# A change to a kernel

A Trainium2 kernel in raw Bass. Each change is traced through the code before it is run; then its result is given, and at the end why.

## The inputs

From the reference program:

~~~python
kernel_name = 'mk_macaron_d1_jaxref_r4_28c420'
~~~

The reference program's inputs, by name, type and shape:

~~~text
L0_attn_x: float32 [1, 4096, 256]
L0_attn_Wk: float32 [256, 256]
L0_attn_Wq: float32 [256, 256]
L0_attn_Wv: float32 [256, 256]
L0_attn_Wo: float32 [256, 256]
L0_attn_bo: float32 [256]
L0_attn_kln_g: float32 [16]
L0_attn_kln_b: float32 [16]
L0_attn_qln_g: float32 [16]
L0_attn_qln_b: float32 [16]
L0_ffn_base_W: float32 [256, 256]
L0_ffn_base_b: float32 [256]
L0_ffn_shared_A: float32 [16, 256]
L0_ffn_shared_B: float32 [256, 16]
L0_ffn_routed_A: float32 [6, 16, 256]
L0_ffn_routed_B: float32 [6, 256, 16]
L0_ffn_router_W: float32 [6, 256]
L0_ffn_router_b: float32 [6]
~~~

## The kernel

This version passes the check below. Parts that the changes do not touch are left out, as marked.

~~~python
import concourse.bass as bass
from concourse import mybir
from contextlib import ExitStack
F32 = mybir.dt.float32
F32R = mybir.dt.float32r
BF16 = mybir.dt.bfloat16
I32 = mybir.dt.int32
ALU = mybir.AluOpType
ACTF = mybir.ActivationFunctionType
AX = mybir.AxisListType
class Program:
    def __init__(self, nc, ctx):
        self.nc, self.ctx = nc, ctx
        self.queues = {"pe": [], "dve": [], "act": [], "pool": [], "sp": []}
        self.sems, self.counts, self.owner = {}, {}, {}
        self.waited = {e: {} for e in self.queues}
    def bump(self, name, by, eng):
        if name not in self.sems:
            self.sems[name] = self.ctx.enter_context(self.nc.semaphore(name))
            self.counts[name] = 0
            self.owner[name] = eng
        assert self.owner[name] == eng, name
        self.counts[name] += by
        return (name, self.counts[name])
    def wait(self, eng, *marks):
        for mark in marks:
            if mark is None:
                continue
            name, value = mark
            if self.waited[eng].get(name, 0) >= value:
                continue
            self.waited[eng][name] = value
            sem = self.sems[name]
            self.queues[eng].append(lambda e, sem=sem, value=value: e.wait_ge(sem, value))
    def do(self, eng, issue, after=(), says=None, by=1):
        self.wait(eng, *after)
        if says is None:
            self.queues[eng].append(issue)
            return None
        mark = self.bump(says, by, eng)
        sem = self.sems[says]
        self.queues[eng].append(lambda e: issue(e).then_inc(sem, by))
        return mark
    def dma(self, eng, out, in_, says, after=()):
        return self.do(eng, lambda e: e.dma_start(out, in_), after, says, 16)
    def only_if_zero(self, eng, flag):
        self.queues[eng].append(("if_zero", flag))
        self.saved = dict(self.saved) if hasattr(self, "saved") else {}
        self.saved[eng] = dict(self.waited[eng])
    def end_if(self, eng):
        self.queues[eng].append(("end", None))
        self.waited[eng] = self.saved[eng]
    def emit(self, eng, e):
        guard = None
        for item in self.queues[eng]:
            if isinstance(item, tuple):
                if item[0] == "if_zero":
                    flag = e.value_load(item[1], min_val=0, max_val=1)
                    guard = e.If(flag == 0)
                    guard.__enter__()
                else:
                    guard.__exit__(None, None, None)
            else:
                item(e)
def build(nc, ap, out, always_general=False):
    T, D = 4096, 256
    P = 128
    NT = T // P
    NH, HS = 16, 16
    NE, R = 6, 16
    NR = (NE + 1) * R
    NA = NR + NE
    EPS = 1e-5
    GT = 4
    CH = 512
    NC = T // CH
    TC = CH // P
    PARTS = 3
    Q_PARTS = [0, 0, 1, 1, 0, 2]
    K_PARTS = [0, 1, 0, 1, 2, 0]
    KR = len(Q_PARTS) * HS
    KS = KR + PARTS
    VO = HS
    VL = HS + 1
    VW = PARTS * VL
    UB = 3
    UW = UB * CH
    NEG = -1e30
    SAFE = 60.0
    SCALE = float(D) ** -0.25
    ctx = ExitStack()
    with ctx:
        pr = Program(nc, ctx)
        def sb(name, shape, dt=F32):
            return ctx.enter_context(nc.sbuf_tensor(name, shape, dt))
        def dram(name, shape, dt):
            return nc.dram_tensor(name, shape, dt, kind="Internal").ap()
        parts_d = dram("parts_d", [PARTS, 4, P, T], BF16)
        shift_d = dram("shift_d", [NH, PARTS, T], BF16)
        x = sb("x", [P, NT, D])
        wide = sb("wide", [P, 2, T])
        xnT = wide
        wide_b = wide[:, :, :].rearrange("p a t -> p (a t)").bitcast(BF16)
        ops = wide_b.rearrange("p (s a t) -> p s a t", s=2, a=2)
        ring = sb("ring", [P, 3 * UW])
        probs = ring[:, 0:3 * UW].rearrange("p (s c) -> p s c", s=3)
        rest = sb("rest", [P, 3, UW], BF16)
        HB = 120
        h_all = ring[:, 0:NT * HB].rearrange("p (n c) -> p n c", n=NT)
        big = sb("big", [P, NT * NH * VL])
        o_all = big[:, :].rearrange("p (n h c) -> p n h c", n=NT, h=NH)
        stage = big[:, 0:2 * PARTS * 4 * CH // 2].bitcast(BF16).rearrange(
            "p (s r b t) -> p s r b t", s=2, r=PARTS, b=4)
        vhi_f = sb("vhi", [P, NT * NH * VW], BF16)
        vhi = vhi_f[:, :].rearrange("p (n h c) -> p n h c", n=NT, h=NH)
        ident = sb("ident", [P, P])
# ... lines 117 to 125 left out
        WB = 2 * PARTS * 4 * CH // 2
        qkT = big[:, WB:WB + 4 * D].rearrange("p (a d) -> p a d", a=2)
        vT = big[:, WB + 4 * D:WB + 6 * D].rearrange("p (a d) -> p a d", a=2)
# ... lines 129 to 131 left out
        bo = sb("bo", [P, D])
        gb = sb("gb", [P, 4])
        gbr = sb("gbr", [1, 4, HS])
        bound = sb("bound", [1, 16])
        flag = sb("flag", [1, 1], I32)
        st = sb("st", [P, NT, 6])
        mv = sb("mv", [P, NT, 2])
        rstd = sb("rstd", [P, NT])
        mix = sb("mix", [P, 2 * D + 2 * GT * NE * NE])
        xn = mix[:, 0:2 * D].rearrange("p (s d) -> p s d", s=2)
        gt, eq = (mix[:, 2 * D + i * GT * NE * NE:2 * D + (i + 1) * GT * NE * NE].rearrange(
            "p (n e f) -> p n e f", n=GT, e=NE) for i in range(2))
        lg = sb("lg", [P, GT, NE])
        ex = sb("ex", [P, GT, NE])
        r3 = sb("r3", [P, 4, GT])
        rank = sb("rank", [P, GT, NE])
        wt = sb("wt", [P, NT, NE + 1])
        hw = sb("hw", [P, 2, NR + 1])
        hT = sb("hT", [NR + 1, 2, P])
        sq = ring[:, 0:2 * CH].rearrange("p (s c) -> p s c", s=2)
        qn = ring[:, 2 * CH:4 * CH].rearrange("p (s c) -> p s c", s=2)
        qT = ring[:, 4 * CH:6 * CH].rearrange("p (s c) -> p s c", s=2)
        qr = ring[:, 6 * CH:8 * CH].rearrange("p (s c) -> p s c", s=2)
        vr = ring[:, 8 * CH:9 * CH].rearrange("p (s c) -> p s c", s=2)
        ss = sb("ss", [P, 2, 2 * NH])
        den = sb("den", [P, NT, NH])
# ... lines 158 to 163 left out
        mT = sb("mT", [PARTS * NT, P], BF16)
        ps = ctx.enter_context(nc.psum_tensor("ps", [P, 8 * CH], F32))
        def bank(b, n=1):
            return ps[:, b * CH:(b + n) * CH]
        bank_free = [None] * 8
        def mm(o, lhsT, rhs, start, stop, after=(), says=None):
            return pr.do("pe", lambda e: e.matmul(o, lhsT, rhs, start=start, stop=stop, skip_group_check=True), after, says)
        def tr(o, in_, idn, after=(), says=None):
            return pr.do("pe", lambda e: e.transpose(o, in_, idn), after, says)
        def act(o, in_, f, after=(), says=None, bias=0.0, scale=1.0):
            if f == ACTF.Copy:
                return pr.do("act", lambda e: e.activation(o, in_, f), after, says)
            return pr.do("act", lambda e: e.activation(o, in_, f, bias=bias, scale=scale), after, says)
        def tt(eng, o, a, b, op, after=(), says=None):
            return pr.do(eng, lambda e: e.tensor_tensor(o, a, b, op), after, says)
        def tsc(eng, o, a, s1, s2, op0, op1, after=(), says=None):
            if s2 is None:
                return pr.do(eng, lambda e: e.tensor_scalar(o, a, s1, None, op0), after, says)
            return pr.do(eng, lambda e: e.tensor_scalar(o, a, s1, s2, op0, op1), after, says)
        def stt(o, a, s, b, op0, op1, after=(), says=None):
            return pr.do("dve", lambda e: e.scalar_tensor_tensor(out=o, in0=a, scalar=s, in1=b, op0=op0, op1=op1), after, says)
        def red(o, a, op, after=(), says=None, absolute=False):
            if absolute:
                return pr.do("dve", lambda e: e.tensor_reduce(o, a, AX.X, op, apply_absolute_value=True), after, says)
            return pr.do("dve", lambda e: e.tensor_reduce(o, a, AX.X, op), after, says)
        def recip(o, a, after=(), says=None):
            return pr.do("dve", lambda e: e.reciprocal(o, a), after, says)
        def copy(eng, o, a, after=(), says=None):
            return pr.do(eng, lambda e: e.tensor_copy(o, a), after, says)
        def memset(eng, o, v, after=(), says=None):
            return pr.do(eng, lambda e: e.memset(o, v), after, says)
        def select(o, pattern, cm, base, op, fill, after=(), says=None):
            return pr.do("pool", lambda e: e.affine_select(out=o, in_=o, compare_op=op, fill=fill, base=base,
                                                           pattern=pattern, channel_multiplier=cm), after, says)
# ... lines 198 to 210 left out
        const_ok = memset("pool", mT[:, :], 0.0, says="const")
        x_v = ap["x"][0].rearrange("(n p) d -> p n d", p=P)
        LT = 4
# ... lines 214 to 217 left out
        A_RAW, B_RAW = 1, 2
# ... lines 219 to 221 left out
        raw_b = wraw[:, B_RAW, :, 0:NR]
        pr.dma("act", raw_a[0:R, :], ap["shared_A"], "w_a")
        pr.dma("act", raw_a[R:NR, :], ap["routed_A"].rearrange("e r d -> (e r) d"), "w_a")
        w_a = pr.dma("act", raw_a[NR:NA, :], ap["router_W"], "w_a")
        pr.dma("act", raw_b[:, :, 0:R], ap["shared_B"].rearrange("(b p) r -> p b r", p=P), "w_b")
        for e_ in range(NE):
            w_b = pr.dma("act", raw_b[:, :, R + e_ * R:R + (e_ + 1) * R],
                         ap["routed_B"][e_].rearrange("(b p) r -> p b r", p=P), "w_b")
        w_bias = pr.dma("act", bT[NR:NR + 1, :], ap["base_b"].rearrange("(a n) -> a n", a=1), "w_bias")
        pr.dma("act", rb[:, :], ap["router_b"].partition_broadcast(P), "w_vec")
        w_vec = pr.dma("act", bo[:, :], ap["bo"].partition_broadcast(P), "w_vec")
        for i, name in enumerate(["qln_g", "qln_b", "kln_g", "kln_b"]):
            for h in range(P // HS):
                pr.dma("sp", gb[h * HS:(h + 1) * HS, i:i + 1], ap[name].rearrange("(a n) -> a n", n=1), "gb_in")
            gb_in = pr.dma("sp", gbr[:, i, :], ap[name].rearrange("(a n) -> a n", a=1), "gb_in")
        shift_zero = None
        for h in range(NH):
            shift_zero = pr.dma("sp", shift_d[h].rearrange("r (n t) -> (r n) t", t=P), mT[:, :], "shift_in", [const_ok])
        sc = pr.do("dve", lambda e: e.tensor_scalar_mul(gb[:, :], gb[:, :], SCALE), [gb_in], "bnd")
        red(bound[:, 0:4].unsqueeze(2), gbr[:, :, :], ALU.max, [gb_in], "bnd", absolute=True)
        b1 = red(bound[:, 0:4].unsqueeze(2), gbr[:, :, :], ALU.max, [("bnd", pr.counts["bnd"])], "bnd", absolute=True)
        b2 = tt("dve", gbr[:, :, :], gbr[:, :, :], gbr[:, :, :], ALU.mult, [b1], "bnd")
        b3 = red(bound[:, 4:8].unsqueeze(2), gbr[:, :, :], ALU.add, [b2], "bnd")
        b4 = act(bound[:, 8:12], bound[:, 4:8], ACTF.Sqrt, [b3], "bnd_sqrt")
        bv = bound[:, :].rearrange("a (k b c) -> a k b c", k=4, c=2)
        b5 = stt(bound[:, 12:14], bv[:, 0, :, 0], float(HS) ** 0.5, bv[:, 2, :, 1], ALU.mult, ALU.add, [b4], "bnd")
        b6 = tt("dve", bound[:, 14:15], bound[:, 12:13], bound[:, 13:14], ALU.mult, [b5], "bnd")
        limit = -1.0 if always_general else SAFE
        b7 = tsc("dve", bound[:, 15:16], bound[:, 14:15], SCALE * SCALE, limit, ALU.mult, ALU.is_le, [b6], "bnd")
        flag_ok = copy("dve", flag[:, :], bound[:, 15:16], [b7], "bnd")
        bank_turn = [0]
        def transpose_in(dst, src, rows, after, n_cols=P):
            b = bank_turn[0] % 4
            bank_turn[0] += 1
            t = tr(bank(b)[0:n_cols, 0:rows], src, ident[0:rows, 0:rows], list(after) + [bank_free[b]], "w_tr")
            bank_free[b] = copy("dve", dst, bank(b)[0:n_cols, 0:rows], [t], "w_cp")
            return bank_free[b]
        for ob in range(2):
            for ib in range(2):
                transpose_in(baseT[:, ib, ob * P:(ob + 1) * P], wraw[:, 0, ob, ib * P:(ib + 1) * P], P, [w_base, const_ok])
        for ib in range(2):
            transpose_in(aT[:, ib, :], raw_a[0:NA, ib * P:(ib + 1) * P], NA, [w_a])
        for ob in range(2):
            ffn_w = transpose_in(bT[0:NR, ob * P:(ob + 1) * P], raw_b[:, ob, :], P, [w_b], NR)
        pe_done = ("w_tr", pr.counts["w_tr"])
        def load_weight(slot, name, free, reload):
            return pr.dma("act", wraw[:, slot, :, :], half(ap[name]), f"w_in_{name}", [free])
        wq_in = load_weight(0, "Wq", pe_done, True)
        wk_in = load_weight(1, "Wk", pe_done, True)
        wv_in = load_weight(2, "Wv", pe_done, True)
        def attention_weights():
            for slot, dst, off, ready in ((0, qkT, 0, wq_in), (1, qkT, D, wk_in), (2, vT, 0, wv_in)):
                for ob in range(2):
                    for ib in range(2):
                        m = transpose_in(dst[:, ib, off + ob * P:off + (ob + 1) * P],
                                         wraw[:, slot, ob, ib * P:(ib + 1) * P], P, [ready])
            used = ("w_tr", pr.counts["w_tr"])
            wo_in = load_weight(0, "Wo", used, True)
            for ob in range(2):
                for ib in range(2):
                    m = transpose_in(woT[:, ib, ob * P:(ob + 1) * P], wraw[:, 0, ob, ib * P:(ib + 1) * P], P, [wo_in])
            a1 = red(wmean[:, :, :].rearrange("p a (h c) -> p (a h) c", c=1), qkT[:, :, :].rearrange("p a (h c) -> p (a h) c", c=HS), ALU.add, [m], "w_mean")
            a2 = pr.do("dve", lambda e: e.tensor_scalar_mul(wmean[:, :, :], wmean[:, :, :], 1.0 / HS), [a1], "w_mean")
            for ib in range(2):
                a3 = tt("dve", qkT[:, ib, :].rearrange("p (h c) -> p h c", c=HS), qkT[:, ib, :].rearrange("p (h c) -> p h c", c=HS),
                        wmean[:, ib, :].unsqueeze(2).broadcast_to([P, 2 * NH, HS]), ALU.subtract, [a2], "w_mean")
            return a3
        def skewed(items, stages):
            for t in range(len(items) + len(stages) - 1):
                for k in reversed(range(len(stages))):
                    if 0 <= t - k < len(items):
                        stages[k](items[t - k])
                yield
        def together(*streams):
            streams = [q for q in streams if q is not None]
            while streams:
                for q in list(streams):
                    try:
                        next(q)
                    except StopIteration:
                        streams.remove(q)
        NG = NT // GT
        group = lambda g: list(range(g * GT, (g + 1) * GT))
        rstd_ok = {}
        def stats(g, ready):
            n0, n1 = g * GT, (g + 1) * GT
            for n in range(n0, n1):
                s = pr.do("dve", lambda e, n=n: e.bn_stats(st[:, n, :], x[:, n, :]), [ready(n)], "ln_st")
                yield
            for n in range(n0, n1):
                s2 = pr.do("dve", lambda e, n=n: e.bn_aggr(mv[:, n, :], st[:, n, :]), [s], "ln_st")
            s3 = act(rstd[:, n0:n1], mv[:, n0:n1, 1], ACTF.Sqrt, [s2], "ln_sqrt", bias=eps[:, :])
            yield
            rstd_ok[g] = recip(rstd[:, n0:n1], rstd[:, n0:n1], [s3], "ln_r")
        xn_free = [None, None]
        xn_ok, xnT_ok = {}, {}
        def scale_tile(n):
            s = n % 2
            xn_ok[n] = tsc("dve", xn[:, s, :], x[:, n, :], mv[:, n, 0:1], rstd[:, n:n + 1], ALU.subtract, ALU.mult,
                           [rstd_ok[n // GT], xn_free[s]], "xn")
        def turn_tile(n):
            s = n % 2
            for ib in range(2):
                t = tr(bank(s)[:, ib * P:(ib + 1) * P], xn[:, s, ib * P:(ib + 1) * P], ident[:, :], [xn_ok[n], bank_free[s]], "xn_tr")
            xn_free[s] = t
            xnT_ok[n] = bank_free[s] = act(xnT[:, :, n * P:(n + 1) * P], bank(s)[:, 0:2 * P].rearrange("p (a t) -> p a t", a=2),
                                           ACTF.Copy, [t], "xnT")
        out_v = out[0].rearrange("(n p) d -> p n d", p=P)
        def feed_forward(ready, after_weights, final, before=None):
            done = {}
            h_ok, wts, hw_ok, hT_ok = {}, {}, {}, {}
            hw_free, hT_free = [None, None], [None, None]
            def inner_a(n):
                for ib in range(2):
                    m = mm(bank(2)[:, 0:NA], xnT[:, ib, n * P:(n + 1) * P], aT[:, ib, :], ib == 0, ib == 1,
                           [xnT_ok[n], after_weights, bank_free[2]], "ff_a")
                h_ok[n] = bank_free[2] = act(h_all[:, n, 0:NA], bank(2)[:, 0:NA], ACTF.Copy, [m], "ff_h")
# ... lines 339 to 367 left out
            def weigh(n):
                s = n % 2
                hw_ok[n] = tt("dve", hw[:, s, 0:NR].rearrange("p (e r) -> p e r", r=R), h_all[:, n, 0:NR].rearrange("p (e r) -> p e r", r=R),
                              wt[:, n, :].unsqueeze(2).broadcast_to([P, NE + 1, R]), ALU.mult, [wts[n // GT], hw_free[s]], "ff_w")
            def turn_inner(n):
                s = n % 2
                hw_free[s] = t = tr(bank(3)[0:NR + 1, 0:P], hw[:, s, :], ident[:, :], [hw_ok[n], bank_free[3]], "ff_tr")
                hT_ok[n] = bank_free[3] = act(hT[:, s, :], bank(3)[0:NR + 1, 0:P], ACTF.Copy, [t, hT_free[s]], "ff_hT")
            def outer(n):
                s = n % 2
                b = 4 + s
                mm(bank(b)[:, 0:D], xnT[:, 0, n * P:(n + 1) * P], baseT[:, 0, :], True, False, [bank_free[b]])
                mm(bank(b)[:, 0:D], xnT[:, 1, n * P:(n + 1) * P], baseT[:, 1, :], False, False)
                m = hT_free[s] = mm(bank(b)[:, 0:D], hT[:, s, :], bT[:, :], False, True, [hT_ok[n], w_bias], "ff_o")
                done[n] = bank_free[b] = stt(x[:, n, :], bank(b)[:, 0:D], 0.5, x[:, n, :], ALU.mult, ALU.add, [m], "ff_x")
                if final and n % 2 == 1:
                    pr.dma("sp", out_v[:, n - 1:n + 1, :], x[:, n - 1:n + 1, :], "out", [done[n]])
            lag = 0 if before is None else 1
            for t in range(NG + 3 + lag):
                part = lambda g, make: make(g) if 0 <= g < NG else None
                together(part(t - 3 - lag, lambda g: skewed(group(g), [weigh, turn_inner, outer])),
                         part(t - 2 - lag, route),
                         part(t - 1 - lag, lambda g: skewed(group(g), [scale_tile, turn_tile, inner_a])),
                         part(t - lag, lambda g: stats(g, ready)),
                         part(t, before) if before is not None else None)
            return done
        x1 = feed_forward(lambda n: x_in[n // LT], ffn_w, False)
        w_centred = attention_weights()
        weights_used = ("w_tr", pr.counts["w_tr"])
        memset("pool", vhi[:, :, :, VO:VO + 1], 1.0, [weights_used], "v_ones")
        for r_ in range(1, PARTS):
            v_ones = memset("pool", vhi[:, :, :, r_ * VL + HS:(r_ + 1) * VL], 0.0, [], "v_ones")
        stage_free = [None, None]
        sq_f, qn_f, qT_f, qr_f, vr_f, ss_f = ([None, None] for _ in range(6))
        ss_ok, qn_ok, qT_ok, qr_ok, vr_ok = {}, {}, {}, {}, {}
        heads = lambda t_: t_.rearrange("p (h c) -> p h c", c=HS)
        def project_qkv(n):
            s = n % 2
            b = 2 + s
            for ib in range(2):
                m = mm(bank(b), xnT[:, ib, n * P:(n + 1) * P], qkT[:, ib, :], ib == 0, ib == 1, [xnT_ok[n], w_centred, bank_free[b]], "qk")
            for ib in range(2):
                mv_ = mm(bank(4 + s)[:, 0:D], xnT[:, ib, n * P:(n + 1) * P], vT[:, ib, :], ib == 0, ib == 1, [bank_free[4 + s]], "v")
            a = act(sq[:, s, :], bank(b), ACTF.Square, [m, sq_f[s]], "qk_sq")
            ss_ok[n] = sq_f[s] = red(ss[:, s, :].unsqueeze(2), heads(sq[:, s, :]), ALU.add, [a, ss_f[s]], "qk_ss")
            v0 = heads(bank(4 + s)[:, 0:D])
            a = act(vhi[:, n, :, 0:HS], v0, ACTF.Copy, [mv_, v_ones], "vcut_a")
            vr_ok[n] = bank_free[4 + s] = tt("dve", heads(vr[:, s, :]), v0, vhi[:, n, :, 0:HS], ALU.subtract, [a, vr_f[s]], "vcut_d")
        def scale_heads(n):
            s = n % 2
            b = 2 + s
            a = act(ss[:, s, :], ss[:, s, :], ACTF.Sqrt, [ss_ok[n]], "qk_rt", bias=eps[:, :], scale=1.0 / HS)
            a = recip(ss[:, s, :], ss[:, s, :], [a], "qk_ss")
            qn_ok[n] = bank_free[b] = ss_f[s] = tt("dve", heads(qn[:, s, :]), heads(bank(b)), ss[:, s, :].unsqueeze(2).broadcast_to([P, 2 * NH, HS]),
                                                   ALU.mult, [a, qn_f[s]], "qk_n")
        def turn_heads(n):
            s = n % 2
            b = 6 + s
            for k in range(4):
                t = tr(bank(b)[:, k * P:(k + 1) * P], qn[:, s, k * P:(k + 1) * P], ident[:, :], [qn_ok[n], bank_free[b]], "qk_tr")
            qn_f[s] = t
            tsc("dve", qT[:, s, 0:2 * P], bank(b)[:, 0:2 * P], gb[:, 0:1], gb[:, 1:2], ALU.mult, ALU.add, [t, qT_f[s], sc], "qk_T")
            qT_ok[n] = bank_free[b] = tsc("dve", qT[:, s, 2 * P:], bank(b)[:, 2 * P:], gb[:, 2:3], gb[:, 3:4], ALU.mult, ALU.add, [t], "qk_T")
            a = act(vhi[:, n, :, VL:VL + HS], heads(vr[:, s, :]), ACTF.Copy, [vr_ok[n]], "vcut_a")
            vr_f[s] = tt("pool", vhi[:, n, :, 2 * VL:2 * VL + HS], heads(vr[:, s, :]), vhi[:, n, :, VL:VL + HS], ALU.subtract, [a], "vcut_p")
        def staged(n, i):
            return stage[:, (n // TC) % 2, i, :, (n % TC) * P:(n % TC + 1) * P]
        def cut_first(n):
            s = n % 2
            full = qT[:, s, :].rearrange("p (b t) -> p b t", b=4)
            left = qr[:, s, :].rearrange("p (b t) -> p b t", b=4)
            a = act(staged(n, 0), full, ACTF.Copy, [qT_ok[n], stage_free[(n // TC) % 2]], "cut_a")
            qr_ok[n] = qT_f[s] = tt("pool", left, full, staged(n, 0), ALU.subtract, [a, qr_f[s]], "cut_p")
        def cut_rest(n):
            s, sg = n % 2, (n // TC) % 2
            left = qr[:, s, :].rearrange("p (b t) -> p b t", b=4)
            a = act(staged(n, 1), left, ACTF.Copy, [qr_ok[n]], "cut_a")
            a = qr_f[s] = tt("pool", staged(n, 2), left, staged(n, 1), ALU.subtract, [a], "cut_p")
            if n % TC == TC - 1:
                c0 = (n // TC) * CH
                for i in range(PARTS):
                    stage_free[sg] = pr.dma("sp", parts_d[i, :, :, c0:c0 + CH].rearrange("b p t -> p b t"), stage[:, sg, i, :, :],
                                            f"parts{sg}", [a])
        qkv = skewed(list(range(NT)), [scale_tile, turn_tile, project_qkv, scale_heads, turn_heads, cut_first, cut_rest])
        def all_stats():
            for g in range(1, NG):
                for _ in stats(g, lambda n: x1[n]):
                    yield
        for _ in stats(0, lambda n: x1[n]):
            pass
        ahead = all_stats()
        for _ in range(3):
            next(ahead)
        together(ahead, ahead, qkv)
        a = ("vcut_p", pr.counts["vcut_p"])
        v_done = a
        x2_ready = [pr.do("pool", lambda e, n=n: e.tensor_tensor(x[:, n, :], x[:, n, :], bo[:, :], ALU.add), [x1[n], rstd_ok[NG - 1], w_vec, xn_free[0], xn_free[1]], "x_bo") for n in range(NT)]
        prep_pe = [("qk", pr.counts["qk"]), ("v", pr.counts["v"])]
        parts_all = [stage_free[0], stage_free[1]]
        def load_operands(h, slot, rows, sem, after):
            blk, row = h // 8, (h % 8) * HS
            for i, (a_, b_) in enumerate(zip(Q_PARTS, K_PARTS)):
                pr.dma("sp", ops[i * HS:(i + 1) * HS, slot, 0, :], parts_d[a_, blk, row:row + HS, :], sem, after)
                mk = pr.dma("sp", ops[i * HS:(i + 1) * HS, slot, 1, :], parts_d[b_, 2 + blk, row:row + HS, :], sem, after)
            if rows == KS:
                mk = pr.dma("sp", ops[KR:KS, slot, 0, :], shift_d[h], sem, after)
            return mk
        engines = ["pe", "dve", "sp"]
        for e_ in engines:
            pr.wait(e_, flag_ok)
            pr.only_if_zero(e_, flag[0:1, 0:1])
        slot_free = [None, None]
        reg_free = [[bank_free[i] for i in range(4)], [bank_free[i] for i in range(4, 8)]]
        turn = 0
        mT_free = shift_zero
        mp_free = None
        for h in range(NH):
            s = h % 2
            ready = load_operands(h, s, KR, f"gen_in{s}", parts_all + prep_pe + [slot_free[s]])
            last = None
            for n in range(NT):
                width = (n + 1) * P
                for k, j0 in enumerate(range(0, width, 4 * CH)):
                    w = min(4 * CH, width - j0)
                    region = bank(4 * (turn % 2), 4)
                    for c0 in range(0, w, CH):
                        cw = min(CH, w - c0)
                        diag = j0 + c0 + cw == width
                        m = mm(region[:, c0:c0 + cw], ops[0:KR, s, 0, n * P:(n + 1) * P], ops[0:KR, s, 1, j0 + c0:j0 + c0 + cw],
                               True, not diag, [ready] + reg_free[turn % 2], None if diag else "gen_mm")
                        if diag:
                            m = mm(region[:, c0 + cw - P:c0 + cw], identb[:, :], maskN[:, :], False, True, [], "gen_mm")
# ... lines 500 to 507 left out
            a = copy("dve", mparts[:, 0, :], mres[:, 0, :], [a], "gen_v")
            a = tt("dve", mres[:, 1, :], mres[:, 0, :], mparts[:, 0, :], ALU.subtract, [a], "gen_v")
            a = copy("dve", mparts[:, 1, :], mres[:, 1, :], [a], "gen_v")
            a = tt("dve", mparts[:, 2, :], mres[:, 1, :], mparts[:, 1, :], ALU.subtract, [a], "gen_v")
            mp_free = a
            b = 4 * (turn % 2)
            t = tr(bank(b)[0:PARTS * NT, 0:P // 2].bitcast(BF16), mparts[:, :, :].rearrange("p r n -> p (r n)"), identb[:, :],
                   [a] + reg_free[turn % 2], "gen_tr")
            a = copy("dve", mT[:, :], bank(b)[0:PARTS * NT, 0:P // 2].bitcast(BF16), [t, mT_free], "gen_v")
            reg_free[turn % 2] = [a]
            turn += 1
            mT_free = pr.dma("sp", shift_d[h].rearrange("r (n t) -> (r n) t", t=P), mT[:, :], "gen_out", [a])
        pr.wait("sp", mT_free)
        pr.wait("pe", *reg_free[0], *reg_free[1])
        gen_last_mm = None
        for e_ in engines:
            pr.end_if(e_)
        units, banks = [], []
        chunk_last = {}
        for h in range(NH):
            for c in range(NC):
                base = TC * c
                rows = [[(j, 0, CH, 0)] for j in range(base + 1)]
                rows.append([(base + 1, P, CH - P, 0), (base + 3, 3 * P, P, CH - P)])
                rows.append([(base + 2, 2 * P, 2 * P, 0)])
                for r_ in rows:
                    banks.append([(h, c) + q for q in r_])
        for i in range(0, len(banks), UB):
            units.append([(q[:5] + (k * CH + q[5],)) for k, bk in enumerate(banks[i:i + UB]) for q in bk])
        seq_last = {}
        for u, un in enumerate(units):
            for i, q in enumerate(un):
                seq_last[(q[0], q[1])] = (u, i)
        ones_rows = memset("dve", ops[KR:KS, :, 1, :], 1.0, [("xnT", pr.counts["xnT"])] + prep_pe, "ones")
        op_ready = {}
        op_free = [prep_pe, prep_pe]
        def fetch(h):
            op_ready[h] = load_operands(h, h % 2, KS, f"op_in{h % 2}", parts_all + [shift_zero] + list(op_free[h % 2]))
        for h in range(2):
            fetch(h)
        unit_free = [[bank_free[i] for i in range(3)], [bank_free[i] for i in range(3, 6)]]
        acc_free = [bank_free[6], bank_free[7]]
        s_done, e_done, r_done, pv_done = {}, {}, {}, {}
        fetched = 2
        probs_h = ring[:, 0:3 * UW].bitcast(BF16).rearrange("p (s c two) -> p s c two", s=3, two=2)
        def scores(u):
            for i, (h, c, j, c0, w, col) in enumerate(units[u]):
                o = bank(3 * (u % 2), UB)[:, col:col + w]
                diag = j >= TC * c
                last_in = i == len(units[u]) - 1
                q0 = c * CH + c0
                m = mm(o, ops[0:KS, h % 2, 1, j * P:(j + 1) * P], ops[0:KS, h % 2, 0, q0:q0 + w],
                       col % CH == 0, not diag, [op_ready[h], ones_rows] + unit_free[u % 2], None if diag or not last_in else "s")
                if diag:
                    m = mm(o[:, 0:P], identb[:, :], maskT[:, :], False, True, [], "s" if last_in else None)
            s_done[u] = m
        def segments(u):
            segs = []
            for (_, _, _, _, w, col) in units[u]:
                if segs and segs[-1][1] == col:
                    segs[-1][1] = col + w
                else:
                    segs.append([col, col + w])
            return segs
        def exps(u):
            for a, b in segments(u):
                e_done[u] = act(probs[:, u % 3, a:b], bank(3 * (u % 2), UB)[:, a:b], ACTF.Exp,
                                [s_done[u], pv_done.get(u - 3)], "exp")
            unit_free[u % 2] = [e_done[u]]
        def rests(u):
            for a, b in segments(u):
                r_done[u] = tt("dve", rest[:, u % 3, a:b], probs[:, u % 3, a:b], probs_h[:, u % 3, a:b, 1], ALU.subtract,
                               [e_done[u], pv_done.get(u - 3)], "rest")
        n_chunk = [0]
        chunk_of = {}
        pending = []
        def finish_chunk(h, c, acc, complete):
            parts = bank(6 + acc)[:, 0:TC * VW].rearrange("p (k r c) -> p k c r", k=TC, r=PARTS)
            acc_free[acc] = pr.do("dve", lambda e: e.tensor_reduce(
                o_all[:, TC * c:TC * (c + 1), h, :].unsqueeze(3), parts, AX.X, ALU.add), [complete], "o_cp")
        def values(u):
            for i, (h, c, j, c0, w, col) in enumerate(units[u]):
                first = j == 0
                if first:
                    chunk_of[(h, c)] = n_chunk[0] % 2
                    n_chunk[0] += 1
                    while pending and pending[0][2] == chunk_of[(h, c)]:
                        finish_chunk(*pending.pop(0))
                acc = chunk_of[(h, c)]
                last = seq_last[(h, c)] == (u, i)
                for k in range(w // P):
                    tile = c0 // P + k
                    o = bank(6 + acc)[:, tile * VW:(tile + 1) * VW]
                    cols = slice(col + k * P, col + (k + 1) * P)
                    ends = k == w // P - 1
                    mm(o, probs_h[:, u % 3, cols, 1], vhi[:, j, h, :], first and k == 0, False,
                       [r_done[u], acc_free[acc] if first else None])
                    m = mm(o, rest[:, u % 3, cols], vhi[:, j, h, :], False, last and ends, [],
                           "pv" if ends and (last or i == len(units[u]) - 1) else None)
                if last:
                    pending.append((h, c, acc, m))
                    if c == NC - 1:
                        op_free[h % 2] = [s_done[u]] if u + 1 not in s_done else [s_done[u + 1]]
                        if h + 2 < NH:
                            fetch(h + 2)
            pv_done[u] = m
        NU = len(units)
        scores(0)
# ... lines 616 to 625 left out
        while pending:
            finish_chunk(*pending.pop(0))
        o_done = ("o_cp", pr.counts["o_cp"])
        for b in range(8):
            bank_free[b] = e_done[NU - 1] if b < 6 else acc_free[b - 6]
        x2, at_ok, atT_ok = {}, {}, {}
        at_f, atT_f = [None, None], [None, None]
        den_ok = recip(den[:, :, :], o_all[:, :, :, VO], [o_done], "o_n")
        def over_sum(n):
            s = n % 2
            at_ok[n] = tt("dve", heads(at[:, s, :]), o_all[:, n, :, 0:HS],
                          den[:, n, :].unsqueeze(2).broadcast_to([P, NH, HS]), ALU.mult, [den_ok, at_f[s]], "o_n")
        def turn_out(n):
            s = n % 2
            for ib in range(2):
                t = tr(bank(6)[:, ib * P:(ib + 1) * P], at[:, s, ib * P:(ib + 1) * P], ident[:, :], [at_ok[n], bank_free[6]], "o_tr")
            at_f[s] = t
            atT_ok[n] = bank_free[6] = act(atT[:, s, :, :], bank(6)[:, 0:2 * P].rearrange("p (a t) -> p a t", a=2), ACTF.Copy, [t, atT_f[s]], "o_T")
        def project_out(n):
            s = n % 2
            for ib in range(2):
                m = mm(bank(7)[:, 0:D], atT[:, s, ib, :], woT[:, ib, :], ib == 0, ib == 1, [atT_ok[n], bank_free[7]], "o_p")
            atT_f[s] = m
            x2[n] = bank_free[7] = tt("dve", x[:, n, :], bank(7)[:, 0:D], x[:, n, :], ALU.add, [m, x2_ready[n]], "o_x")
        feed_forward(lambda n: x2[n], ffn_w, True, before=lambda g: skewed(group(g), [over_sum, turn_out, project_out]))
        pr.wait("sp", ("out", pr.counts["out"]))
        block = ctx.enter_context(nc.Block())
        @block.sync
        def _(e):
            pr.emit("sp", e)
        @block.gpsimd
        def _(e):
            pr.emit("pool", e)
        @block.scalar
        def _(e):
            pr.emit("act", e)
        @block.vector
        def _(e):
            pr.emit("dve", e)
        @block.tensor
        def _(e):
            pr.emit("pe", e)
INPUTS = {
# ... lines 669 to 673 left out
def kernel(**inputs):
# ... lines 675 to 679 left out
    for name, short in INPUTS.items():
        a = np.ascontiguousarray(inputs[name])
        arrays[f"in_{short}"] = a
        aps[short] = nc.dram_tensor(f"in_{short}", a.shape, mybir.dt.from_np(a.dtype), kind="ExternalInput").ap()
    shape = tuple(inputs["L0_attn_x"].shape)
    out = nc.dram_tensor("out_x", shape, F32, kind="ExternalOutput").ap()
# ... lines 686 to 689 left out
~~~

## The check

Each version is built for the chip and then run in the instruction-level simulator with its race detector on. The run must end, and the outputs must be finite and agree with the reference within bounds. A version can fail by a data race, a semaphore race, a deadlock, NaN or inf, wrong values, a read of memory that it has not written, or a refusal by the build. The simulator fills memory that was never written with NaN and refuses most reads of bytes that still belong to an earlier tile. The race detector takes semaphore waits and drains, with what follows from them, as order. Queue order serves between TensorE's matmuls and transposes, except in the row-tile case below; on another engine it does not order a compute instruction's write after an earlier compute instruction's read, whatever the distance. It also counts as data races, when nothing orders them, two engines on one PSUM bank and 32-partition quadrant, reads included; two matmuls from different row tiles of one tiling mode into one bank and quadrant; and two Pool instructions in which different Q7 cores both read or both write the same 16 partitions, the cores being counted from each operand's start partition. A wait on an engine's compute instruction covers its earlier compute instructions. Most reads of SBUF or PSUM bytes last written under another tensor's name are refused, padding included.

## Change 1, to the kernel above

~~~diff
--- before.py
+++ after.py
@@ -141,6 +141,7 @@
         xn = mix[:, 0:2 * D].rearrange("p (s d) -> p s d", s=2)
         gt, eq = (mix[:, 2 * D + i * GT * NE * NE:2 * D + (i + 1) * GT * NE * NE].rearrange(
             "p (n e f) -> p n e f", n=GT, e=NE) for i in range(2))
+        xt = sb("xt", [P, 2, 2, P])
         lg = sb("lg", [P, GT, NE])
         ex = sb("ex", [P, GT, NE])
         r3 = sb("r3", [P, 4, GT])
@@ -230,25 +231,6 @@
         w_bias = pr.dma("act", bT[NR:NR + 1, :], ap["base_b"].rearrange("(a n) -> a n", a=1), "w_bias")
         pr.dma("act", rb[:, :], ap["router_b"].partition_broadcast(P), "w_vec")
         w_vec = pr.dma("act", bo[:, :], ap["bo"].partition_broadcast(P), "w_vec")
-        for i, name in enumerate(["qln_g", "qln_b", "kln_g", "kln_b"]):
-            for h in range(P // HS):
-                pr.dma("sp", gb[h * HS:(h + 1) * HS, i:i + 1], ap[name].rearrange("(a n) -> a n", n=1), "gb_in")
-            gb_in = pr.dma("sp", gbr[:, i, :], ap[name].rearrange("(a n) -> a n", a=1), "gb_in")
-        shift_zero = None
-        for h in range(NH):
-            shift_zero = pr.dma("sp", shift_d[h].rearrange("r (n t) -> (r n) t", t=P), mT[:, :], "shift_in", [const_ok])
-        sc = pr.do("dve", lambda e: e.tensor_scalar_mul(gb[:, :], gb[:, :], SCALE), [gb_in], "bnd")
-        red(bound[:, 0:4].unsqueeze(2), gbr[:, :, :], ALU.max, [gb_in], "bnd", absolute=True)
-        b1 = red(bound[:, 0:4].unsqueeze(2), gbr[:, :, :], ALU.max, [("bnd", pr.counts["bnd"])], "bnd", absolute=True)
-        b2 = tt("dve", gbr[:, :, :], gbr[:, :, :], gbr[:, :, :], ALU.mult, [b1], "bnd")
-        b3 = red(bound[:, 4:8].unsqueeze(2), gbr[:, :, :], ALU.add, [b2], "bnd")
-        b4 = act(bound[:, 8:12], bound[:, 4:8], ACTF.Sqrt, [b3], "bnd_sqrt")
-        bv = bound[:, :].rearrange("a (k b c) -> a k b c", k=4, c=2)
-        b5 = stt(bound[:, 12:14], bv[:, 0, :, 0], float(HS) ** 0.5, bv[:, 2, :, 1], ALU.mult, ALU.add, [b4], "bnd")
-        b6 = tt("dve", bound[:, 14:15], bound[:, 12:13], bound[:, 13:14], ALU.mult, [b5], "bnd")
-        limit = -1.0 if always_general else SAFE
-        b7 = tsc("dve", bound[:, 15:16], bound[:, 14:15], SCALE * SCALE, limit, ALU.mult, ALU.is_le, [b6], "bnd")
-        flag_ok = copy("dve", flag[:, :], bound[:, 15:16], [b7], "bnd")
         bank_turn = [0]
         def transpose_in(dst, src, rows, after, n_cols=P):
             b = bank_turn[0] % 4
@@ -314,7 +296,7 @@
             yield
             rstd_ok[g] = recip(rstd[:, n0:n1], rstd[:, n0:n1], [s3], "ln_r")
         xn_free = [None, None]
-        xn_ok, xnT_ok = {}, {}
+        xn_ok, xnT_ok, xt_free = {}, {}, [None, None]
         def scale_tile(n):
             s = n % 2
             xn_ok[n] = tsc("dve", xn[:, s, :], x[:, n, :], mv[:, n, 0:1], rstd[:, n:n + 1], ALU.subtract, ALU.mult,
@@ -391,23 +373,69 @@
                          part(t - lag, lambda g: stats(g, ready)),
                          part(t, before) if before is not None else None)
             return done
+        for i, name in enumerate(["qln_g", "qln_b", "kln_g", "kln_b"]):
+            for h in range(P // HS):
+                pr.dma("sp", gb[h * HS:(h + 1) * HS, i:i + 1], ap[name].rearrange("(a n) -> a n", n=1), "gb_in")
+            gb_in = pr.dma("sp", gbr[:, i, :], ap[name].rearrange("(a n) -> a n", a=1), "gb_in")
+        shift_zero = None
+        for h in range(NH):
+            shift_zero = pr.dma("sp", shift_d[h].rearrange("r (n t) -> (r n) t", t=P), mT[:, :], "shift_in", [const_ok])
         x1 = feed_forward(lambda n: x_in[n // LT], ffn_w, False)
+        sc = pr.do("dve", lambda e: e.tensor_scalar_mul(gb[:, :], gb[:, :], SCALE), [gb_in], "bnd")
+        red(bound[:, 0:4].unsqueeze(2), gbr[:, :, :], ALU.max, [gb_in], "bnd", absolute=True)
+        b1 = red(bound[:, 0:4].unsqueeze(2), gbr[:, :, :], ALU.max, [("bnd", pr.counts["bnd"])], "bnd", absolute=True)
+        b2 = tt("dve", gbr[:, :, :], gbr[:, :, :], gbr[:, :, :], ALU.mult, [b1], "bnd")
+        b3 = red(bound[:, 4:8].unsqueeze(2), gbr[:, :, :], ALU.add, [b2], "bnd")
+        b4 = act(bound[:, 8:12], bound[:, 4:8], ACTF.Sqrt, [b3], "bnd_sqrt")
+        bv = bound[:, :].rearrange("a (k b c) -> a k b c", k=4, c=2)
+        b5 = stt(bound[:, 12:14], bv[:, 0, :, 0], float(HS) ** 0.5, bv[:, 2, :, 1], ALU.mult, ALU.add, [b4], "bnd")
+        b6 = tt("dve", bound[:, 14:15], bound[:, 12:13], bound[:, 13:14], ALU.mult, [b5], "bnd")
+        limit = -1.0 if always_general else SAFE
+        b7 = tsc("dve", bound[:, 15:16], bound[:, 14:15], SCALE * SCALE, limit, ALU.mult, ALU.is_le, [b6], "bnd")
+        flag_ok = copy("dve", flag[:, :], bound[:, 15:16], [b7], "bnd")
         w_centred = attention_weights()
         weights_used = ("w_tr", pr.counts["w_tr"])
         memset("pool", vhi[:, :, :, VO:VO + 1], 1.0, [weights_used], "v_ones")
         for r_ in range(1, PARTS):
             v_ones = memset("pool", vhi[:, :, :, r_ * VL + HS:(r_ + 1) * VL], 0.0, [], "v_ones")
+        def load_operands(h, sem, after, shift=True, t0=0, t1=T):
+            slot, blk, row = h % 2, h // 8, (h % 8) * HS
+            for i, (a_, b_) in enumerate(zip(Q_PARTS, K_PARTS)):
+                pr.dma("sp", ops[i * HS:(i + 1) * HS, slot, 0, t0:t1], parts_d[a_, blk, row:row + HS, t0:t1], sem, after)
+                mk = pr.dma("sp", ops[i * HS:(i + 1) * HS, slot, 1, t0:t1], parts_d[b_, 2 + blk, row:row + HS, t0:t1], sem, after)
+            if shift:
+                mk = pr.dma("sp", ops[KR:KS, slot, 0, t0:t1], shift_d[h][:, t0:t1], sem, after)
+            return mk
+        ff_pe = ("ff_o", pr.counts["ff_o"])
+        ones_rows = memset("dve", ops[KR:KS, :, 1, :], 1.0, [ff_pe], "ones")
+        op_ready = {}
+        parts_ok = {}
+        BLOCKS = {0: 1, 1: 4}
+        def fetch_first(c):
+            for h, k in BLOCKS.items():
+                if c % k == k - 1:
+                    mk = load_operands(h, f"op_first{h}_{c // k}", [parts_ok[i] for i in range(c - k + 1, c + 1)] + [ff_pe, shift_zero],
+                                       t0=(c - k + 1) * CH, t1=(c + 1) * CH)
+                    for i in range(c - k + 1, c + 1):
+                        op_ready[(h, i)] = mk
         stage_free = [None, None]
         sq_f, qn_f, qT_f, qr_f, vr_f, ss_f = ([None, None] for _ in range(6))
-        ss_ok, qn_ok, qT_ok, qr_ok, vr_ok = {}, {}, {}, {}, {}
+        ss_ok, qn_ok, qT_ok, qr_ok, vr_ok, v_ok = {}, {}, {}, {}, {}, {}
         heads = lambda t_: t_.rearrange("p (h c) -> p h c", c=HS)
+        def turn_tile_small(n):
+            s = n % 2
+            for ib in range(2):
+                t = tr(bank(s)[:, ib * P:(ib + 1) * P], xn[:, s, ib * P:(ib + 1) * P], ident[:, :], [xn_ok[n], bank_free[s]], "xn_tr")
+            xn_free[s] = t
+            xnT_ok[n] = bank_free[s] = act(xt[:, s, :, :], bank(s)[:, 0:2 * P].rearrange("p (a t) -> p a t", a=2),
+                                           ACTF.Copy, [t, xt_free[s]], "xnT")
         def project_qkv(n):
             s = n % 2
             b = 2 + s
             for ib in range(2):
-                m = mm(bank(b), xnT[:, ib, n * P:(n + 1) * P], qkT[:, ib, :], ib == 0, ib == 1, [xnT_ok[n], w_centred, bank_free[b]], "qk")
+                m = mm(bank(b), xt[:, s, ib, :], qkT[:, ib, :], ib == 0, ib == 1, [xnT_ok[n], w_centred, bank_free[b]], "qk")
             for ib in range(2):
-                mv_ = mm(bank(4 + s)[:, 0:D], xnT[:, ib, n * P:(n + 1) * P], vT[:, ib, :], ib == 0, ib == 1, [bank_free[4 + s]], "v")
+                mv_ = xt_free[s] = mm(bank(4 + s)[:, 0:D], xt[:, s, ib, :], vT[:, ib, :], ib == 0, ib == 1, [bank_free[4 + s]], "v")
             a = act(sq[:, s, :], bank(b), ACTF.Square, [m, sq_f[s]], "qk_sq")
             ss_ok[n] = sq_f[s] = red(ss[:, s, :].unsqueeze(2), heads(sq[:, s, :]), ALU.add, [a, ss_f[s]], "qk_ss")
             v0 = heads(bank(4 + s)[:, 0:D])
@@ -429,7 +457,7 @@
             tsc("dve", qT[:, s, 0:2 * P], bank(b)[:, 0:2 * P], gb[:, 0:1], gb[:, 1:2], ALU.mult, ALU.add, [t, qT_f[s], sc], "qk_T")
             qT_ok[n] = bank_free[b] = tsc("dve", qT[:, s, 2 * P:], bank(b)[:, 2 * P:], gb[:, 2:3], gb[:, 3:4], ALU.mult, ALU.add, [t], "qk_T")
             a = act(vhi[:, n, :, VL:VL + HS], heads(vr[:, s, :]), ACTF.Copy, [vr_ok[n]], "vcut_a")
-            vr_f[s] = tt("pool", vhi[:, n, :, 2 * VL:2 * VL + HS], heads(vr[:, s, :]), vhi[:, n, :, VL:VL + HS], ALU.subtract, [a], "vcut_p")
+            v_ok[n] = vr_f[s] = tt("pool", vhi[:, n, :, 2 * VL:2 * VL + HS], heads(vr[:, s, :]), vhi[:, n, :, VL:VL + HS], ALU.subtract, [a], "vcut_p")
         def staged(n, i):
             return stage[:, (n // TC) % 2, i, :, (n % TC) * P:(n % TC + 1) * P]
         def cut_first(n):
@@ -446,9 +474,11 @@
             if n % TC == TC - 1:
                 c0 = (n // TC) * CH
                 for i in range(PARTS):
-                    stage_free[sg] = pr.dma("sp", parts_d[i, :, :, c0:c0 + CH].rearrange("b p t -> p b t"), stage[:, sg, i, :, :],
+                    parts_ok[n // TC] = stage_free[sg] = pr.dma("sp", parts_d[i, :, :, c0:c0 + CH].rearrange("b p t -> p b t"), stage[:, sg, i, :, :],
                                             f"parts{sg}", [a])
-        qkv = skewed(list(range(NT)), [scale_tile, turn_tile, project_qkv, scale_heads, turn_heads, cut_first, cut_rest])
+                if n // TC >= 1:
+                    fetch_first(n // TC - 1)
+        qkv = skewed(list(range(NT)), [scale_tile, turn_tile_small, project_qkv, scale_heads, turn_heads, cut_first, cut_rest])
         def all_stats():
             for g in range(1, NG):
                 for _ in stats(g, lambda n: x1[n]):
@@ -459,31 +489,25 @@
         for _ in range(3):
             next(ahead)
         together(ahead, ahead, qkv)
+        fetch_first(NC - 1)
         a = ("vcut_p", pr.counts["vcut_p"])
         v_done = a
         x2_ready = [pr.do("pool", lambda e, n=n: e.tensor_tensor(x[:, n, :], x[:, n, :], bo[:, :], ALU.add), [x1[n], rstd_ok[NG - 1], w_vec, xn_free[0], xn_free[1]], "x_bo") for n in range(NT)]
         prep_pe = [("qk", pr.counts["qk"]), ("v", pr.counts["v"])]
         parts_all = [stage_free[0], stage_free[1]]
-        def load_operands(h, slot, rows, sem, after):
-            blk, row = h // 8, (h % 8) * HS
-            for i, (a_, b_) in enumerate(zip(Q_PARTS, K_PARTS)):
-                pr.dma("sp", ops[i * HS:(i + 1) * HS, slot, 0, :], parts_d[a_, blk, row:row + HS, :], sem, after)
-                mk = pr.dma("sp", ops[i * HS:(i + 1) * HS, slot, 1, :], parts_d[b_, 2 + blk, row:row + HS, :], sem, after)
-            if rows == KS:
-                mk = pr.dma("sp", ops[KR:KS, slot, 0, :], shift_d[h], sem, after)
-            return mk
         engines = ["pe", "dve", "sp"]
         for e_ in engines:
             pr.wait(e_, flag_ok)
             pr.only_if_zero(e_, flag[0:1, 0:1])
         slot_free = [None, None]
+        first_ok = [op_ready[q] for q in sorted(op_ready)]
         reg_free = [[bank_free[i] for i in range(4)], [bank_free[i] for i in range(4, 8)]]
         turn = 0
         mT_free = shift_zero
         mp_free = None
         for h in range(NH):
             s = h % 2
-            ready = load_operands(h, s, KR, f"gen_in{s}", parts_all + prep_pe + [slot_free[s]])
+            ready = load_operands(h, f"gen_in{s}", parts_all + prep_pe + first_ok + [slot_free[s]], shift=False)
             last = None
             for n in range(NT):
                 width = (n + 1) * P
@@ -517,7 +541,8 @@
             reg_free[turn % 2] = [a]
             turn += 1
             mT_free = pr.dma("sp", shift_d[h].rearrange("r (n t) -> (r n) t", t=P), mT[:, :], "gen_out", [a])
-        pr.wait("sp", mT_free)
+        for h in range(2):
+            pr.wait("pe", load_operands(h, f"gen_in{h}", [slot_free[h], mT_free]))
         pr.wait("pe", *reg_free[0], *reg_free[1])
         gen_last_mm = None
         for e_ in engines:
@@ -538,13 +563,12 @@
         for u, un in enumerate(units):
             for i, q in enumerate(un):
                 seq_last[(q[0], q[1])] = (u, i)
-        ones_rows = memset("dve", ops[KR:KS, :, 1, :], 1.0, [("xnT", pr.counts["xnT"])] + prep_pe, "ones")
-        op_ready = {}
-        op_free = [prep_pe, prep_pe]
+        op_free = [None, None]
+        scratch_done = [("cut_p", pr.counts["cut_p"])]
         def fetch(h):
-            op_ready[h] = load_operands(h, h % 2, KS, f"op_in{h % 2}", parts_all + [shift_zero] + list(op_free[h % 2]))
-        for h in range(2):
-            fetch(h)
+            for c in range(NC):
+                op_ready[(h, c)] = None
+            op_ready[(h, 0)] = load_operands(h, f"op_in{h % 2}", parts_all + [shift_zero] + list(op_free[h % 2]))
         unit_free = [[bank_free[i] for i in range(3)], [bank_free[i] for i in range(3, 6)]]
         acc_free = [bank_free[6], bank_free[7]]
         s_done, e_done, r_done, pv_done = {}, {}, {}, {}
@@ -557,7 +581,7 @@
                 last_in = i == len(units[u]) - 1
                 q0 = c * CH + c0
                 m = mm(o, ops[0:KS, h % 2, 1, j * P:(j + 1) * P], ops[0:KS, h % 2, 0, q0:q0 + w],
-                       col % CH == 0, not diag, [op_ready[h], ones_rows] + unit_free[u % 2], None if diag or not last_in else "s")
+                       col % CH == 0, not diag, [op_ready[(h, c)], ones_rows] + unit_free[u % 2], None if diag or not last_in else "s")
                 if diag:
                     m = mm(o[:, 0:P], identb[:, :], maskT[:, :], False, True, [], "s" if last_in else None)
             s_done[u] = m
@@ -572,7 +596,7 @@
         def exps(u):
             for a, b in segments(u):
                 e_done[u] = act(probs[:, u % 3, a:b], bank(3 * (u % 2), UB)[:, a:b], ACTF.Exp,
-                                [s_done[u], pv_done.get(u - 3)], "exp")
+                                [s_done[u], pv_done.get(u - 3)] + scratch_done, "exp")
             unit_free[u % 2] = [e_done[u]]
         def rests(u):
             for a, b in segments(u):
@@ -584,7 +608,7 @@
         def finish_chunk(h, c, acc, complete):
             parts = bank(6 + acc)[:, 0:TC * VW].rearrange("p (k r c) -> p k c r", k=TC, r=PARTS)
             acc_free[acc] = pr.do("dve", lambda e: e.tensor_reduce(
-                o_all[:, TC * c:TC * (c + 1), h, :].unsqueeze(3), parts, AX.X, ALU.add), [complete], "o_cp")
+                o_all[:, TC * c:TC * (c + 1), h, :].unsqueeze(3), parts, AX.X, ALU.add), [complete] + parts_all, "o_cp")
         def values(u):
             for i, (h, c, j, c0, w, col) in enumerate(units[u]):
                 first = j == 0
@@ -601,7 +625,7 @@
                     cols = slice(col + k * P, col + (k + 1) * P)
                     ends = k == w // P - 1
                     mm(o, probs_h[:, u % 3, cols, 1], vhi[:, j, h, :], first and k == 0, False,
-                       [r_done[u], acc_free[acc] if first else None])
+                       [r_done[u], v_ok[j], acc_free[acc] if first else None])
                     m = mm(o, rest[:, u % 3, cols], vhi[:, j, h, :], False, last and ends, [],
                            "pv" if ends and (last or i == len(units[u]) - 1) else None)
                 if last:
@@ -630,11 +654,14 @@
             bank_free[b] = e_done[NU - 1] if b < 6 else acc_free[b - 6]
         x2, at_ok, atT_ok = {}, {}, {}
         at_f, atT_f = [None, None], [None, None]
-        den_ok = recip(den[:, :, :], o_all[:, :, :, VO], [o_done], "o_n")
+        den_ok = {}
         def over_sum(n):
             s = n % 2
+            g = n // GT
+            if g not in den_ok:
+                den_ok[g] = recip(den[:, g * GT:(g + 1) * GT, :], o_all[:, g * GT:(g + 1) * GT, :, VO], [o_done], "o_n")
             at_ok[n] = tt("dve", heads(at[:, s, :]), o_all[:, n, :, 0:HS],
-                          den[:, n, :].unsqueeze(2).broadcast_to([P, NH, HS]), ALU.mult, [den_ok, at_f[s]], "o_n")
+                          den[:, n, :].unsqueeze(2).broadcast_to([P, NH, HS]), ALU.mult, [den_ok[g], at_f[s]], "o_n")
         def turn_out(n):
             s = n % 2
             for ib in range(2):
~~~

### Trace

1. Hunks in order.
 - New SBUF `xt` [128,2,2,128] F32.
 - The gb, gbr and shift DMAs move to just before the first `feed_forward`. The `bound`/`flag` chain moves to after it.
 - `xt_free` is added.
 - `load_operands` moves up and takes a column range. `ones_rows` moves up behind `ff_pe`. `fetch_first` is new, with semaphores `op_first0_0..7` and `op_first1_0..1`.
 - `turn_tile_small` and `project_qkv` use `xt`. `v_ok` and `parts_ok` are recorded, and `cut_rest` calls `fetch_first`.
 - The general branch waits `first_ok` and reloads heads 0 and 1 at its end.
 - `op_ready` is keyed by (h, c). `exps` waits `scratch_done`, `finish_chunk` waits `parts_all`, `values` waits `v_ok[j]`, and `den` is computed per group.

2. Space. `xt` costs 2·2·128·4 = 2048 B per partition. The large printed tensors are x 32768, wide 32768, ring 18432, rest 9216, big 34816 and vhi 52224, together 180224 B. The smaller printed ones add about 12 KB. Some declarations are left out, so the total cannot be formed. About 208 KiB is usable, and growth is small.

3. Moved setup. Does anything in the first `feed_forward` need `sc` or `flag`? The printed readers of `gb` are in `turn_heads`, which waits `sc`, and `flag` is read after `pr.wait(e_, flag_ok)`. Both come later. Inside the chain every true dependency keeps its mark: b1, b2, b3, b4 on ACT, b5, b6, b7. The shift DMAs still wait `const_ok`. This hunk is order-neutral.

4. `ops` shares `wide` with `xnT`. Can an early fetch or the ones memset overwrite tiles still in use? `ff_pe` is the count of "ff_o" after `outer(31)`, whose matmuls read `xnT` for both ib. The Trainium skill's PSUM page says matmuls complete in program order, so `ff_pe` covers all "ff_a" and "ff_o" reads, and through them the ACT writes. Projection now reads only `xt`, and no qkv stage writes `xnT`. Memset rows 96..98 of a=1 are disjoint from DMA rows 0..95 and from shift rows 96..98 of a=0. Closed by `[ff_pe]` and `+ [ff_pe, shift_zero]`.

5. `xt` slots. Tile 0 writes slot 0 from ACT, and the QK matmuls wait `xnT_ok[0]`. Tile 2 waits `xt_free[0]`, the last "v" matmul of tile 0, which follows its QK matmuls. Tile 31 waits tile 29. Both ib halves are written before they are read.

6. `fetch_first` trips. At n=7 (chunk 1) the SP queue gets three parts1 DMAs, then `fetch_first(0)`, which waits parts0 ≥ 48. At chunk 4, `fetch_first(3)` loads head 0 columns 1536:2048 and head 1 columns 0:2048, after `parts_ok[0..3]`. At chunk 7, `fetch_first(6)` runs, and `fetch_first(7)` follows `together`. Each `op_first0_c` gets 13 DMAs, 208 in all, and the mark is the full value. Could the wait for parts0 ≥ 48 be met by chunk 2 increments? The chunk 2 DMAs sit behind that wait on SP, and ACT's `cut_first(8)` waits `stage_free[0]` = 48 as well. No other increment can meet it. SP blocks only on DMAs already issued, so no cycle forms.

7. Do scores read only loaded columns? Head 0 chunk c reads K tiles up to 4c+3 and Q inside chunk c. PE waits `op_first0_0`, then `_1`, and so on in chunk order, so earlier chunks are already covered. Head 1 waits `_0` for chunks 0..3 and `_1` for 4..7. For h ≥ 2 only (h,0) has a mark and the rest are None; chunk 0 comes first on PE and that mark covers the full T load. Refilling a slot waits `op_free`, a score mark that follows PE's waits on the first loads. `op_free = [None, None]` is never consumed for h < 2, because the initial fetches are gone.

8. `ring` reuse. Scores no longer wait for every parts DMA, so may exp overwrite live scratch? Slot 0 is floats 0:1536 (sq, half of qn), slot 1 is 1536:3072, and slot 2 is 3072:4608 (qr, vr). `scratch_done` is the last "cut_p", the subtract of tile 31 in `cut_rest`. Back from it the chain runs ACT cut, pool cut, DVE qT, PE transpose, DVE qn, ACT sqrt, DVE square sum. The "vcut_p" reads of vr come earlier on Pool (`turn_heads(31)` is at t=35, `cut_rest(31)` at t=37), and each waited the ACT read. All scratch readers are covered.

9. `big` reuse. `o_all` overlaps stage (floats 0:6144) and qkT/vT (6144:7680). `finish_chunk` waits `[complete] + parts_all`. `parts_all` holds the last DMAs out of both stage halves, and `complete` is a PE mark later than every projection matmul. Closed.

10. `vhi`. With the old full wait gone, are the residual columns written before values read them? `v_ok[j]` is Pool's third-part write. It waits the ACT second-part copy, ACT's first-part copy came earlier, and the Pool memsets precede it. The wait stands ahead of both matmuls for tile j.

11. PSUM handover. Units start on banks 0..2 and 3..5 behind `bank_free`, which now holds "xnT", "qk_n" and "vcut_d" marks. Banks 6 and 7 wait "qk_T". "qk_n" follows ACT's square read through the ss chain, and "vcut_d" waits the ACT read. No two engines meet in a bank.

12. General branch. The first load waits `first_ok`, so the early reads of `shift_d` and writes of `ops` are finished before "gen_out" rewrites `shift_d`. At the end heads 0 and 1 are reloaded with shift after `slot_free[h]` and `mT_free`, and PE waits both. The removed `pr.wait("sp", mT_free)` is subsumed by that load's `after`, so head 2's later shift read stays ordered. If the branch is skipped, the wait tables are restored and the early operands with zero shift stand. Part of this branch is left out (500 to 507).

13. Tail. `den_ok[g]` is made on the first tile of each group, waits `o_done`, and writes just the 4 tiles its group reads. The second `feed_forward` writes `xnT` over `ops` only behind x2, hence after all scores on PE. `x2_ready` keeps `xn_free`, still updated by `turn_tile_small`, so reads of x precede the bias add.

14. No fault follows from the printed lines. The riskiest new access is operand DMA into `wide` while projection is still running, and it is closed by `ff_pe` plus projection's move to `xt`. Next is exp over `ring`, closed by `scratch_done`. Residual doubt rests on omitted declarations and the omitted main-loop lines. The forecast is a pass.

Verdict before the run: it passes the check (chance of passing: 86 in 100).

### Result

The version passed the check.

## Why change 1 passed

A near version failed with a data race:

~~~text
RaceCondition: Single-core race (core 0)
WRITE(ring) without proper synchronization with prior op READ(ring) which is Pool instruction #118, but this WRITE is only synchronized with Pool instructions through #117.
Prior Instruction I-1063 :  PL TensorTensor wait:S[cut_a]>=64 out=[dt.bfloat16@big_set+10624:[[17408, 128], [512, 4], [1, 128]]] in=[dt.float32@ring_set+3584:[[4608, 128], [1, 512]], dt.bfloat16@big_set+8576:[[17408, 128], [512, 4], [1, 128]]] op=AluOpType.subtract  update:S[cut_p]++1
[cut]
~~~

From that version to this one:

~~~diff
--- before.py
+++ after.py
@@ -565,4 +565,5 @@
                 seq_last[(q[0], q[1])] = (u, i)
         op_free = [None, None]
+        scratch_done = [("cut_p", pr.counts["cut_p"])]
         def fetch(h):
             for c in range(NC):
@@ -596,5 +597,5 @@
             for a, b in segments(u):
                 e_done[u] = act(probs[:, u % 3, a:b], bank(3 * (u % 2), UB)[:, a:b], ACTF.Exp,
-                                [s_done[u], pv_done.get(u - 3)], "exp")
+                                [s_done[u], pv_done.get(u - 3)] + scratch_done, "exp")
             unit_free[u % 2] = [e_done[u]]
         def rests(u):
@@ -608,5 +609,5 @@
             parts = bank(6 + acc)[:, 0:TC * VW].rearrange("p (k r c) -> p k c r", k=TC, r=PARTS)
             acc_free[acc] = pr.do("dve", lambda e: e.tensor_reduce(
-                o_all[:, TC * c:TC * (c + 1), h, :].unsqueeze(3), parts, AX.X, ALU.add), [complete], "o_cp")
+                o_all[:, TC * c:TC * (c + 1), h, :].unsqueeze(3), parts, AX.X, ALU.add), [complete] + parts_all, "o_cp")
         def values(u):
             for i, (h, c, j, c0, w, col) in enumerate(units[u]):
~~~

The easiest place to break is `ring`. It holds the projection scratch (`sq`, `qn`, `qT`, `qr`, `vr`) and, under `probs`, the exp outputs. Before the change, head 0's scores waited `parts_all`, so exps followed the last "cut_p". Now they wait for the transfers marked in `op_ready[(h, c)]`, and if the general branch is skipped, chunk 0 of head 0 can start before the final cuts end.

The near version lacked `+ scratch_done` in `exps`. Its message names a Pool read at `ring_set+3584`, which is `qr` slot 1. The operand offsets 8576 and 10624 and `S[cut_a]>=64` (two per tile, 32 tiles) identify tile 31's subtract in `cut_rest`. The writer is not named; likely it is unit 2's exp, whose slot covers floats 3072:4608. "Through #117" fits: ACT had waited `qr_ok[31]`, likely #117, but nothing on ACT waited #118.

`scratch_done = [("cut_p", pr.counts["cut_p"])]` is exactly that instruction's mark. The rule, from the check's terms and the message: a write on one engine needs a semaphore path from another engine's earlier read.

`[complete] + parts_all` likewise keeps `o_all` off `stage` in `big` until the parts DMAs have read it. No message shown here tests that line.

On a chip. No chip run of this version is shown, and a pass in the simulator leaves that open.

The trace in hindsight. The forecast was right. Step 8 decided it: the last "cut_p" is tile 31's subtract in `cut_rest`, the read the near version left unordered. Step 9 closed the matching risk in `big`.

Step 6 is false in one clause: "SP blocks only on DMAs already issued". SP also waits `ff_pe`, a PE mark, in `fetch_first`, and a "cut_p" Pool mark before each chunk's parts DMAs. Neither closes a cycle, as the pass confirms for this run.

Steps 2 and 12 rested partly on left-out lines. The pass settles that the build found space. Whether the run took the general branch is not shown.

To carry over. When a change replaces a wait on all earlier transfers with per-chunk waits, list every buffer aliased onto the old scratch, and check that its first new writer waits on the scratch's last reader, on whichever engine that runs.
